# A change to a kernel

A Trainium2 kernel in Tile for eight cores. Each change is traced through the code before it is run; then its result is given, and at the end why.

## The reference

~~~python
import numpy as np
import jax
import jax.numpy as jnp
def _softmax(x, axis=-1):
    return jax.nn.softmax(x, axis=axis)
def _gelu(x):
    return jax.nn.gelu(x, approximate=True)
def _silu(x):
    return jax.nn.silu(x)
def _sigmoid(x):
    return jax.nn.sigmoid(x)
def _layernorm(x, axis=-1, eps=1e-05):
    m = jnp.mean(x, axis=axis, keepdims=True)
    v = jnp.var(x, axis=axis, keepdims=True)
    return (x - m) / jnp.sqrt(v + eps)
def _scatter_add(tgt, idx, src, axis=0):
    return tgt.at[idx].add(src)
def _segment_sum(src, seg, n):
    return jax.ops.segment_sum(src, seg, n)
kernel_name = 'mk_flamingo_gated_d1_seqx_r8_ebb956'
def setup_float32(seed: int=0):
    np.random.seed(seed)
    _w = jnp.asarray
    def _rec_inputs():
        import jax
        import jax.numpy as jnp
        _rk = jax.random.key(0)
        x = -0.0002928 + 1 * jax.random.normal(jax.random.fold_in(_rk, 1), (32, 100, 128), jnp.float32)
        _lenS = 100 - jax.random.randint(jax.random.fold_in(_rk, 7), (32,), 0, max(1, 100 // 4) + 1, jnp.int32)
        _lenS2 = 1444 - jax.random.randint(jax.random.fold_in(_rk, 8), (32,), 0, max(1, 1444 // 4) + 1, jnp.int32)
        _ctx_1024P = jax.random.normal(jax.random.fold_in(_rk, 11), (32, 16, 128), jnp.float32)
        _ctx_1024c = jax.random.dirichlet(jax.random.fold_in(_rk, 511), 0.3 * jnp.ones((16,), jnp.float32), (32, 1444))
        _ctx_1024t = jnp.einsum('bsk,bkd->bsd', _ctx_1024c, _ctx_1024P)
        _ctx_1024t = _ctx_1024t * jax.lax.rsqrt(jnp.mean(jnp.square(_ctx_1024t)) + 1e-12) * 0.953939
        ctx_1024 = -0.000292821 + 1.00034 * (_ctx_1024t + 0.3 * jax.random.normal(jax.random.fold_in(_rk, 611), (32, 1444, 128), jnp.float32))
        _g = jax.random.normal(jax.random.fold_in(_rk, 9001), (2, 1), jnp.float32)
        _g = jnp.sign(_g) * jnp.maximum(jnp.abs(_g), 1.0) + (_g == 0) * 1.0
        g_xattn = _g[0]
        g_ffn = _g[1]
        return (x, ctx_1024, g_xattn, g_ffn)
    x, ctx_1024, g_xattn, g_ffn = _rec_inputs()
    def _L0_xattn_setup():
        import jax, jax.numpy as jnp
        import numpy as np
        HIDDEN = 128
        HEADS = 16
        HEAD_DIM = HIDDEN // HEADS
        SCALE = 1.0 / np.sqrt(HEAD_DIM).astype(np.float32)
        key = jax.random.key(0)
        ks = jax.random.split(key, 8)
        b, t = (2, 256)
        x = jax.random.normal(ks[0], (b, t, HIDDEN), dtype=jnp.float32)
        context = x
        s = 0.02
        Wq = jax.random.normal(ks[1], (HIDDEN, HIDDEN), dtype=jnp.float32) * s
        Wk = jax.random.normal(ks[2], (HIDDEN, HIDDEN), dtype=jnp.float32) * s
        Wv = jax.random.normal(ks[3], (HIDDEN, HIDDEN), dtype=jnp.float32) * s
        Wo = jax.random.normal(ks[4], (HIDDEN, HIDDEN), dtype=jnp.float32) * s
        bo = jnp.zeros((HIDDEN,), dtype=jnp.float32)
        return {'x': x, 'context': context, 'Wq': Wq, 'Wk': Wk, 'Wv': Wv, 'Wo': Wo, 'bo': bo}
    _L0_xattn_all = _L0_xattn_setup()
    _L0_xattn_in = {k: v for k, v in _L0_xattn_all.items() if k in ('Wq', 'Wk', 'Wv', 'Wo', 'bo')}
    del _L0_xattn_all
    def _L0_ffn_setup():
        import jax, jax.numpy as jnp
        import numpy as np
        HIDDEN = 128
        NUM_EXPERTS = 8
        TOP_K = 2
        key = jax.random.key(0)
        k_x, k_r, k_w1, k_w2 = jax.random.split(key, 4)
        x = jax.random.normal(k_x, (4, 256, HIDDEN), dtype=jnp.float32)
        router_w = jax.random.normal(k_r, (NUM_EXPERTS, HIDDEN), dtype=jnp.float32) * HIDDEN ** (-0.5)
        w1 = jax.random.normal(k_w1, (NUM_EXPERTS, HIDDEN, 2 * HIDDEN), dtype=jnp.float32) * HIDDEN ** (-0.5)
        w2 = jax.random.normal(k_w2, (NUM_EXPERTS, 2 * HIDDEN, HIDDEN), dtype=jnp.float32) * (2 * HIDDEN) ** (-0.5)
        return {'x': x, 'router_w': router_w, 'w1': w1, 'w2': w2}
    _L0_ffn_all = _L0_ffn_setup()
    _L0_ffn_in = {k: v for k, v in _L0_ffn_all.items() if k in ('router_w', 'w1', 'w2')}
    del _L0_ffn_all
    return {'x': x, 'ctx_1024': ctx_1024, 'g_xattn': g_xattn, 'g_ffn': g_ffn, 'L0_xattn_Wq': _L0_xattn_in['Wq'], 'L0_xattn_Wk': _L0_xattn_in['Wk'], 'L0_xattn_Wv': _L0_xattn_in['Wv'], 'L0_xattn_Wo': _L0_xattn_in['Wo'], 'L0_xattn_bo': _L0_xattn_in['bo'], 'L0_ffn_router_w': _L0_ffn_in['router_w'], 'L0_ffn_w1': _L0_ffn_in['w1'], 'L0_ffn_w2': _L0_ffn_in['w2']}
def reference_float32(x, ctx_1024, g_xattn, g_ffn, L0_xattn_Wq, L0_xattn_Wk, L0_xattn_Wv, L0_xattn_Wo, L0_xattn_bo, L0_ffn_router_w, L0_ffn_w1, L0_ffn_w2):
    import jax
    import jax.numpy as jnp
    def _L0_xattn_ref(x, context, Wq, Wk, Wv, Wo, bo):
        import jax, jax.numpy as jnp
        import numpy as np
        HIDDEN = 128
        HEADS = 16
        HEAD_DIM = HIDDEN // HEADS
        SCALE = 1.0 / np.sqrt(HEAD_DIM).astype(np.float32)
        b, t, c = x.shape
        kv_t = context.shape[1]
        q = x @ Wq.T
        k = context @ Wk.T
        v = context @ Wv.T
        q = q.reshape(b, t, HEADS, HEAD_DIM).transpose(0, 2, 1, 3)
        k = k.reshape(b, kv_t, HEADS, HEAD_DIM).transpose(0, 2, 1, 3)
        v = v.reshape(b, kv_t, HEADS, HEAD_DIM).transpose(0, 2, 1, 3)
        scores = jnp.einsum('bhqd,bhkd->bhqk', q, k) * SCALE
        causal = jnp.tril(jnp.ones((t, kv_t), dtype=bool))
        scores = jnp.where(causal[None, None, :, :], scores, -jnp.inf)
        probs = jax.nn.softmax(scores, axis=-1)
        y = jnp.einsum('bhqk,bhkd->bhqd', probs, v)
        y = y.transpose(0, 2, 1, 3).reshape(b, t, c)
        return y @ Wo.T + bo
    def _L0_ffn_ref(x, router_w, w1, w2):
        import jax, jax.numpy as jnp
        import numpy as np
        HIDDEN = 128
        NUM_EXPERTS = 8
        TOP_K = 2
        bsz, seq, hidden = x.shape
        tokens = x.reshape(-1, hidden)
        logits = tokens @ router_w.T
        topk_vals, topk_idx = jax.lax.top_k(logits, TOP_K)
        weights = jax.nn.softmax(topk_vals, axis=-1)
        h = jnp.einsum('td,edf->etf', tokens, w1)
        h = jax.nn.gelu(h, approximate=False)
        out_all = jnp.einsum('etf,efd->etd', h, w2)
        out_ted = jnp.transpose(out_all, (1, 0, 2))
        gathered = jnp.take_along_axis(out_ted, topk_idx[:, :, None], axis=1)
        output = jnp.sum(weights[:, :, None] * gathered, axis=1)
        return output.reshape(bsz, seq, hidden)
    x = x + jnp.tanh(g_xattn[0]) * _L0_xattn_ref(_layernorm(x, axis=-1), ctx_1024, L0_xattn_Wq, L0_xattn_Wk, L0_xattn_Wv, L0_xattn_Wo, L0_xattn_bo)
    x = x + jnp.tanh(g_ffn[0]) * _L0_ffn_ref(_layernorm(x, axis=-1), L0_ffn_router_w, L0_ffn_w1, L0_ffn_w2)
    return x
_drawn_inputs = setup_float32
def setup_float32(seed=0):
    import zlib
    import numpy as np
    out = dict(_drawn_inputs(seed))
    spreads = {'L0_xattn_bo': (0.0, 0.1)}
    factors = {'L0_xattn_Wq': 8.0, 'L0_xattn_Wk': 8.0}
    for name, (base, spread) in spreads.items():
        noise = np.random.default_rng([zlib.crc32(name.encode()), seed]).standard_normal(out[name].shape)
        drawn = base * np.exp(spread * noise) if base else spread * noise
        out[name] = jnp.asarray(drawn.astype(out[name].dtype))
    for name, factor in factors.items():
        out[name] = (out[name] * factor).astype(out[name].dtype)
    return out
def setup_inputs():
    return {k: jnp.asarray(v).astype(jnp.bfloat16) for k, v in setup_float32(0).items()}
def reference(**inputs):
    out = reference_float32(**{k: v.astype(jnp.float32) for k, v in inputs.items()})
    return jax.tree.map(lambda v: v.astype(jnp.bfloat16), out)
~~~

## The kernel

This version passes the check below.

~~~python
import numpy as np
from concourse import bass, mybir
F32 = mybir.dt.float32
BF = mybir.dt.bfloat16
ALU = mybir.AluOpType
ACT = mybir.ActivationFunctionType
ENG = mybir.EngineType
CORES = ("core_a", "core_b", "hbm")
NB, T, D, E = 4, 100, 128, 8
NK = 448
def input_shard_spec():
    return {"x": (CORES, None, None), "ctx_1024": (CORES, None, None)}
def kernel(tc, ins, outs):
    nc = tc.nc
    x, ctx, out = ins["x"], ins["ctx_1024"], outs[0]
    SCALE = float(1.0 / np.sqrt(np.float32(8)))
    uid = [0]
    with (
        tc.sbuf_pool(name="sb", bufs=1) as sb,
        tc.psum_pool(name="ps", bufs=1) as ps,
        tc.manual_schedule(engines={ENG.PE, ENG.Activation, ENG.DVE, ENG.Pool, ENG.SP}),
    ):
        def bank(k, shape, dt=F32, nb=1):
            uid[0] += 1
            n = int(np.prod(shape[1:]))
            t = ps.tile(
                [128, nb * (512 if dt == F32 else 1024)], dt, offset=2048 * k, name=f"b{k}_{uid[0]}"
            )
            v = t[0 : shape[0], 0:n]
            if len(shape) == 3:
                v = v.rearrange("p (a b) -> p a b", a=shape[1])
            elif len(shape) == 4:
                v = v.rearrange("p (a b c) -> p a b c", a=shape[1], b=shape[2])
            return v
        def S(shape, dt, nm):
            return sb.tile(shape, dt, name=nm)
        xt = S([T, 2, 2, D], BF, "xt")
        nc.sync.dma_start(
            out=xt[:].rearrange("p h j d -> p h (j d)"),
            in_=x.rearrange("b t d -> (b t d)").rearrange("(h p f) -> p h f", h=2, p=T),
        )
        ct = S([T, 4, D], BF, "ct")
        nc.scalar.dma_start(
            out=ct[:].rearrange("q r d -> q (r d)"),
            in_=ctx[:, 0:T, :].rearrange("b (p r) d -> b p (r d)", r=4),
        )
        wa = {n: S([D, D], BF, "wa" + n) for n in ["Wk", "Wq", "Wv", "Wo"]}
        nc.sync.dma_start(out=wa["Wk"][:], in_=ins["L0_xattn_Wk"][:, :])
        nc.sync.dma_start(out=wa["Wq"][:], in_=ins["L0_xattn_Wq"][:, :])
        nc.scalar.dma_start(out=wa["Wv"][:], in_=ins["L0_xattn_Wv"][:, :])
        gs = S([T, 2], BF, "gs")
        nc.sync.dma_start(out=gs[:, 0:1], in_=ins["g_xattn"][:].partition_broadcast(T))
        nc.sync.dma_start(out=gs[:, 1:2], in_=ins["g_ffn"][:].partition_broadcast(T))
        bo = S([T, D], BF, "bo")
        nc.sync.dma_start(out=bo[:], in_=ins["L0_xattn_bo"][:].partition_broadcast(T))
        rw = S([E, D], BF, "rw")
        nc.sync.dma_start(out=rw[:], in_=ins["L0_ffn_router_w"][:, :])
        nc.sync.dma_start(out=wa["Wo"][:], in_=ins["L0_xattn_Wo"][:, :])
        w1s = S([D, E, 256], BF, "w1s")
        nc.sync.dma_start(out=w1s[:], in_=ins["L0_ffn_w1"].rearrange("e d f -> d e f"))
        w2s = S([128, E, 2, D], BF, "w2s")
        nc.sync.dma_start(
            out=w2s[:].rearrange("p e c d -> p e (c d)"),
            in_=ins["L0_ffn_w2"].rearrange("e (p c) d -> p e (c d)", c=2),
        )
        warm_in = S([128, 512], BF, "warm_in")
        nc.vector.memset(warm_in[:], 0.0)
        def warm(n, k, cols=512):
            w = bank(k, [128, cols])
            for _ in range(n):
                nc.tensor.matmul(w, warm_in[:, 0:128], warm_in[:, 0:cols], start=True, stop=True)
        scr = S([1, 2], F32, "scr")
        nc.vector.memset(scr[:], 0.0)
        nc.scalar.activation(scr[:, 1:2], scr[:, 0:1], ACT.Exp)
        identb = S([128, 128], BF, "identb")
        nc.gpsimd.memset(identb[:], 1.0)
        nc.gpsimd.affine_select(
            identb[:], identb[:], pattern=[[-1, 128]], compare_op=ALU.is_equal, fill=0.0, base=0, channel_multiplier=1
        )
        tri = S([128, 64], BF, "tri")
        nc.vector.memset(tri[:], 1.0)
        for hh in range(2):
            tv = tri[64 * hh : 64 * hh + 64, :]
            nc.gpsimd.affine_select(
                tv, tv, pattern=[[1, 64]], compare_op=ALU.is_ge, fill=0.0, base=0, channel_multiplier=-1
            )
        ntri = S([128, 36], BF, "ntri")
        nc.vector.memset(ntri[:], 0.0)
        for hh in range(2):
            tv = ntri[64 * hh : 64 * hh + 64, :]
            nc.gpsimd.affine_select(
                tv, tv, pattern=[[1, 36]], compare_op=ALU.is_ge, fill=-1e30, base=0, channel_multiplier=-1
            )
        hm3 = S([128, 4, 4], F32, "hm3")
        nc.vector.memset(hm3[:], 1.0)
        nc.gpsimd.affine_select(
            hm3[:], hm3[:], pattern=[[-32, 4], [-8, 4]], compare_op=ALU.is_ge, fill=0.0, base=0, channel_multiplier=1
        )
        nc.gpsimd.affine_select(
            hm3[:], hm3[:], pattern=[[32, 4], [8, 4]], compare_op=ALU.is_ge, fill=0.0, base=7, channel_multiplier=-1
        )
        sts = S([T, 4, 2, 9], F32, "sts")
        nc.vector.memset(sts[:], 0.0)
        nc.vector.memset(sts[:, :, :, 8:9], 128.0 * 1e-5)
        mhalf = S([T, 1], F32, "mhalf")
        nc.vector.memset(mhalf[:], -0.5)
        identf = S([128, 128], F32, "identf")
        nc.vector.tensor_copy(identf[:], identb[:])
        hm = S([128, 4], F32, "hm")
        nc.vector.tensor_reduce(
            hm[:], hm3[:].rearrange("p g j -> p j g"), axis=mybir.AxisListType.X, op=ALU.max
        )
        ctT = S([D, NK], BF, "ctT")
        nc.vector.memset(ctT[:, 400:NK], 0.0)
        vx = S([128, 4, 16, 9], BF, "vx")
        nc.vector.memset(vx[:, :, :, 8:9], 1.0)
        pA = [[S([128, 828], BF, f"pA{h}{g}") for g in range(2)] for h in range(2)]
        pB = [[S([128, 288], BF, f"pB{h}{g}") for g in range(2)] for h in range(2)]
        for h in range(2):
            for g in range(2):
                nc.vector.memset(pA[h][g][:, 800:828], 0.0)
        hTs = [S([128, 2, 428], BF, f"hT{i}") for i in range(3)]
        for i in range(3):
            nc.vector.memset(hTs[i][:, :, 400:428], 0.0)
        def ln_apply(dst, src, mv, rs):
            for j in range(2):
                nc.vector.tensor_scalar(
                    dst[:, j, :], src[:, j, :], mv[:, j, 0:1], rs[:, j : j + 1], ALU.subtract, ALU.mult
                )
        def ln_bn(src, i):
            for j in range(2):
                nc.vector.bn_stats(sts[:, i, j, 0:6], src[:, j, :])
        def ln_agg(i):
            mv = S([T, 2, 2], F32, f"mv{i}")
            for j in range(2):
                nc.vector.bn_aggr(mv[:, j, :], sts[:, i, j, :])
            return mv
        def ln_pow(mv, i):
            rs = S([T, 2], F32, f"rs{i}")
            nc.gpsimd.tensor_tensor(rs[:], mv[:, :, 1], mhalf[:].to_broadcast([T, 2]), ALU.pow)
            return mv, rs
        xc = [S([T, 2, D], BF, f"xc{h}") for h in range(2)]
        def ln_center(h, src, mv):
            for j in range(2):
                nc.vector.tensor_scalar(xc[h][:, j, :], src[:, j, :], mv[:, j, 0:1], None, ALU.subtract)
        def ln_scale(h, dst, rs):
            for j in range(2):
                nc.vector.tensor_scalar(dst[:, j, :], xc[h][:, j, :], rs[:, j : j + 1], None, ALU.mult)
        def wtrans(n, k, eng):
            p = bank(k, [128, D], BF)
            nc.tensor.transpose(p, wa[n][:], identb[:])
            w = S([128, D], BF, n + "T")
            eng(w[:], p)
            return w[:]
        qx = [S([128, 2, 4, T], BF, f"qx{h}") for h in range(2)]
        xn = [S([T, 2, D], BF, f"xn{h}") for h in range(2)]
        def query_T(h, copy):
            px = bank(6, [128, 2, T], BF)
            for j in range(2):
                nc.tensor.transpose(px[:, j, :], xn[h][:, j, :], identb[0:T, 0:T])
            xnT = S([128, 2 * T], BF, f"xnT{h}")
            copy(xnT[:].rearrange("p (t j) -> p j t", j=2), px)
            return xnT
        def q_mm(xnT, k):
            psq = bank(k, [128, 2, T])
            nc.tensor.matmul(psq.rearrange("p b t -> p (b t)"), WqT, xnT[:], start=True, stop=True)
            return psq
        warm(6, 7)
        pst = bank(0, [128, 4, T], BF)
        for r in range(4):
            nc.tensor.transpose(pst[:, r, :], ct[:, r, :], identb[0:T, 0:T])
        nc.scalar.copy(
            ctT[:, 0:400].rearrange("p (b q r) -> p r b q", b=4, r=4), pst.rearrange("p r (b q) -> p r b q", b=4)
        )
        ln_bn(xt[:, 0, :, :], 0)
        ln10 = ln_pow(ln_agg(0), 0)
        ln_bn(xt[:, 1, :, :], 1)
        mv1 = ln_agg(1)
        WkT = wtrans("Wk", 1, nc.vector.tensor_copy)
        ln11 = ln_pow(mv1, 1)
        selg = S([E, 4, 128], BF, "selg")
        nc.gpsimd.memset(selg[:], 1.0)
        nc.gpsimd.affine_select(
            selg[:], selg[:], pattern=[[-1, 4], [0, 128]], compare_op=ALU.is_equal, fill=0.0, base=-4,
            channel_multiplier=1,
        )
        WqT = wtrans("Wq", 2, nc.scalar.copy)
        psk = bank(4, [128, NK])
        nc.tensor.matmul(psk, WkT, ctT[:], start=True, stop=True)
        kT = S([128, NK], BF, "kT")
        nc.scalar.copy(kT[:], psk)
        ln_apply(xn[0], xt[:, 0, :, :], *ln10)
        xnT0 = query_T(0, nc.vector.tensor_copy)
        WvT = wtrans("Wv", 3, nc.scalar.copy)
        ln_apply(xn[1], xt[:, 1, :, :], *ln11)
        rst = S([E, 6], F32, "rst")
        rmv = S([E, 2], F32, "rmv")
        rwc = S([E, D], F32, "rwc")
        rwT = S([D, E], F32, "rwT")
        phg = S([T, 1], F32, "phg")
        warm(1, 7)
        q0a = q_mm(xnT0, 7)
        q0b = q_mm(xnT0, 2)
        psv = bank(5, [128, 2, 2, D])
        for hf in range(2):
            for ab in range(2):
                for bi in range(2):
                    k0 = (2 * hf + bi) * T + 64 * ab
                    nc.tensor.matmul(
                        psv[64 * bi : 64 * bi + 64, hf, ab, :], ctT[:, k0 : k0 + 64], WvT, start=True, stop=True
                    )
        for i in range(2):
            nc.vector.tensor_scalar(qx[0][:, :, i, :], q0a, hm[:, i : i + 1], None, ALU.mult)
        for i in range(2, 4):
            nc.scalar.mul(qx[0][:, :, i, :], q0b, hm[:, i : i + 1])
        xnT1 = query_T(1, nc.vector.tensor_copy)
        nc.vector.bn_stats(rst[:], rw[:])
        tg = S([T, 2], F32, "tg")
        nc.scalar.activation(tg[:], gs[:], ACT.Tanh)
        nc.scalar.copy(vx[:, :, :, 0:8], psv.rearrange("p h a (n d) -> p (h a) n d", d=8))
        def stile(k):
            uid[0] += 1
            return ps.tile([128, 2, 512], F32, offset=2048 * k, name=f"s{uid[0]}")
        def scores(h, gp, which, k):
            s = stile(k)
            for gi in range(2):
                g = 2 * gp + gi
                r = slice(32 * g, 32 * g + 32)
                if which == 1:
                    nc.tensor.matmul(
                        s[:, gi, 0:144].rearrange("p (j t) -> p j t", j=4), identb[:],
                        ntri[:].unsqueeze(1).to_broadcast([128, 4, 36]), start=True, stop=False,
                    )
            for gi in range(2):
                g = 2 * gp + gi
                r = slice(32 * g, 32 * g + 32)
                for bi in range(2):
                    k0 = (2 * h + bi) * T
                    o = slice(64 * bi, 64 * bi + 64)
                    if which == 0:
                        nc.tensor.matmul(
                            s[o, gi, 0:400], kT[r, k0 : k0 + 64],
                            qx[h][r, bi, :, :].rearrange("p j t -> p (j t)"), start=True, stop=True,
                        )
                    else:
                        nc.tensor.matmul(
                            s[o, gi, 0:144], kT[r, k0 + 64 : k0 + 128], qx[h][r, bi, :, 64:T],
                            start=False, stop=True,
                        )
            return s
        def expo(h, gp, which, s):
            n = 400 if which == 0 else 144
            p = (pA if which == 0 else pB)[h][gp]
            nc.scalar.activation(
                p[:, 0 : 2 * n].rearrange("p (g f) -> p g f", g=2), s[:, :, 0:n], ACT.Exp, scale=SCALE
            )
        def mask(h, gp):
            v = pA[h][gp][:, 0:800].rearrange("p (g t) -> p g t", g=8)[:, :, 0:64]
            nc.vector.tensor_tensor(v, v, tri[:].unsqueeze(1).to_broadcast([128, 8, 64]), ALU.mult)
        def pv(h, gp, ab, y):
            for hh in range(8):
                hd = gp * 8 + hh
                for bi in range(2):
                    if ab == 0:
                        rr = slice(64 * bi, 64 * bi + 64)
                        nc.tensor.matmul(
                            y[:, bi, 9 * hd : 9 * hd + 9], pA[h][gp][rr, hh * T : hh * T + 128],
                            vx[rr, 2 * h, hd, :], start=(hd == 0), stop=False,
                        )
                    else:
                        rr = slice(64 * bi, 64 * bi + 36)
                        nc.tensor.matmul(
                            y[64:T, bi, 9 * hd : 9 * hd + 9], pB[h][gp][rr, hh * 36 : hh * 36 + 36],
                            vx[rr, 2 * h + 1, hd, :], start=False, stop=False,
                        )
        def pv_close(h, y):
            for bi in range(2):
                rr = slice(64 * bi, 64 * bi + 64)
                nc.tensor.matmul(
                    y[:, bi, 144:153], pA[h][0][rr, 0:128], vx[rr, 2 * h, 0, :], start=False, stop=True
                )
        rD = S([T, 2, 2, 16], F32, "rD")
        yn = [S([T, 2, D], BF, f"yn{h}") for h in range(2)]
        yT = [S([128, T, 2], BF, f"yT{h}") for h in range(2)]
        x1 = [S([T, 2, D], F32, f"x1{h}") for h in range(2)]
        x2 = [S([T, 2, D], BF, f"x2{h}") for h in range(2)]
        x2T = [S([128, 2, T], BF, f"x2T{h}") for h in range(2)]
        x1F = [S([128, 2, T], F32, f"x1F{h}") for h in range(2)]
        yv = lambda p: p[0:T, :, 0:144].rearrange("p b (h n) -> p b h n", n=9)
        def norm_a(h, pyf):
            nc.vector.reciprocal(rD[:, h, :, :], yv(pyf)[:, :, :, 8])
        def norm_b(h, pyf):
            nc.vector.tensor_tensor(
                yn[h][:].rearrange("p b (n d) -> p b n d", d=8), yv(pyf)[:, :, :, 0:8],
                rD[:, h, :, :].unsqueeze(3).to_broadcast([T, 2, 16, 8]), ALU.mult,
            )
        def y_T(h, k, copy):
            p = bank(k, [128, 2, T], BF)
            for bi in range(2):
                nc.tensor.transpose(p[:, bi, :], yn[h][:, bi, :], identb[0:T, 0:T])
            copy(yT[h][:].rearrange("p t j -> p (t j)"), p.rearrange("p b t -> p (b t)"))
        def wo(h, k):
            p = bank(k, [T, 2, D])
            for j in range(2):
                nc.tensor.matmul(p[:, j, :], yT[h][:, :, j], WoT, start=True, stop=True)
            return p
        def resid(h, p):
            nc.vector.scalar_tensor_tensor(x1[h][:], p, tg[:, 0:1], xb[:, h, :, :], ALU.mult, ALU.add)
        def x1_T(h, k, copy):
            p = bank(k, [128, 2, T])
            for j in range(2):
                nc.tensor.transpose(p[:, j, :], x1[h][:, j, :], identf[0:T, 0:T])
            copy(x1F[h][:], p)
        def x2_T(h, k, copy):
            p = bank(k, [128, 2, T], BF)
            for j in range(2):
                nc.tensor.transpose(p[:, j, :], x2[h][:, j, :], identb[0:T, 0:T])
            copy(x2T[h][:], p)
        rt = [dict(
            m8=S([T, 2, 8], F32, f"m8{h}"), dl=S([T, 2], F32, f"dl{h}"),
            th=S([T, 2], F32, f"th{h}"), s=S([T, 2, E], F32, f"s{h}"), q=S([T, 2, E], F32, f"q{h}"),
        ) for h in range(2)]
        bc = lambda ap: ap.to_broadcast([T, 2, E])
        def logits(h, k):
            lg = bank(k, [T, 2, E])
            for j in range(2):
                nc.tensor.matmul(lg[:, j, :], x1F[h][:, j, :], rwT[:], start=True, stop=True)
            return lg
        def router_a(h, lg, rs):
            r = rt[h]
            for j in range(2):
                nc.vector.max(r["m8"][:, j, :], lg[:, j, :])
            for j in range(2):
                nc.vector.tensor_scalar(
                    r["dl"][:, j : j + 1], r["m8"][:, j, 0:1], r["m8"][:, j, 1:2], rs[:, j : j + 1],
                    ALU.subtract, ALU.mult,
                )
        def router_q(h, lg):
            r = rt[h]
            nc.vector.tensor_tensor(r["s"][:], lg, bc(r["m8"][:, :, 1:2]), ALU.is_ge)
            nc.vector.tensor_tensor(r["q"][:], lg, bc(r["m8"][:, :, 0:1]), ALU.is_equal)
            nc.vector.scalar_tensor_tensor(r["q"][:], r["q"][:], 2.0, r["s"][:], ALU.mult, ALU.subtract)
        def router_pool(h, lg, rs):
            r = rt[h]
            tt = nc.gpsimd.tensor_tensor
            for j in range(2):
                nc.vector.max(r["m8"][:, j, :], lg[:, j, :])
            tt(r["dl"][:], r["m8"][:, :, 0], r["m8"][:, :, 1], ALU.subtract)
            tt(r["dl"][:], r["dl"][:], rs[:], ALU.mult)
            nc.vector.tensor_tensor(r["s"][:], lg, bc(r["m8"][:, :, 1:2]), ALU.is_ge)
            nc.vector.tensor_tensor(r["q"][:], lg, bc(r["m8"][:, :, 0:1]), ALU.is_equal)
            tt(r["q"][:], r["q"][:], r["q"][:], ALU.add)
            tt(r["q"][:], r["q"][:], r["s"][:], ALU.subtract)
        def router_pool2(h):
            r = rt[h]
            tt = nc.gpsimd.tensor_tensor
            tt(r["q"][:], r["q"][:], bc(r["th"][:].unsqueeze(2)), ALU.mult)
            tt(wg[h][:], r["q"][:], r["s"][:], ALU.add)
        def router_b(h):
            r = rt[h]
            nc.scalar.activation(r["th"][:], r["dl"][:], ACT.Tanh, scale=0.5)
        wg = [S([T, 2, E], F32, f"wg{h}") for h in range(2)]
        def router_c(h):
            r = rt[h]
            for j in range(2):
                nc.vector.scalar_tensor_tensor(
                    wg[h][:, j, :], r["q"][:, j, :], r["th"][:, j : j + 1], r["s"][:, j, :], ALU.mult, ALU.add
                )
        wgT = S([E, 2 * T], BF, "wgT")
        gb = S([128, 4, 200], BF, "gb")
        def gate_T(k, copy):
            p = bank(k, [E, 2, T])
            for j in range(2):
                nc.tensor.transpose(p[:, j, :], wg[1][:, j, :], identf[0:T, 0:T])
            copy(wgT[:], p.rearrange("p j t -> p (j t)"))
        def gate_bc(i, k, copy):
            p = bank(k, [128, 2, 200])
            for e in range(2):
                nc.tensor.matmul(p[:, e, :], selg[:, 2 * i + e, :], wgT[:], start=True, stop=True)
            copy(gb[:, 2 * i : 2 * i + 2, :], p)
        def mm1(h, ep):
            p = stile(2 * (ep % 2))
            for ei in range(2):
                for c in range(2):
                    nc.tensor.matmul(
                        p[:, ei, c * 200 : c * 200 + 200],
                        w1s[:, 2 * ep + ei, :].rearrange("p (f c) -> p c f", c=2)[:, c, :],
                        x2T[h][:].rearrange("p j t -> p (j t)"),
                        start=True, stop=True,
                    )
            return p
        def gelu(u, p):
            nc.scalar.activation(hTs[u % 3][:, :, 0:400], p[:, :, 0:400], ACT.Gelu)
        def gate(u, i, n):
            v = hTs[u % 3][:, i % 2 : i % 2 + n, 0:400].rearrange("p e (c t) -> p e c t", c=2)
            g = gb[:, i : i + n, :].unsqueeze(2).to_broadcast([128, n, 2, 200])
            nc.vector.tensor_tensor(v, v, g, ALU.mult)
        def mm2g(u, pa, i):
            h, ep = units[u]
            for c in range(2):
                for j in range(2):
                    o = c * 200 + j * T
                    nc.tensor.matmul(
                        pa[:, j, :], hTs[u % 3][:, i, o : o + 128], w2s[:, 2 * ep + i, c, :],
                        start=False, stop=(u == 7 and i == 1 and c == 1 and j == 1),
                    )
        def mm2(u):
            h, ep = units[u]
            p = bank(4 + u % 2, [128, 2, 2, D])
            for ei in range(2):
                for j in range(2):
                    for c in range(2):
                        o = c * 200 + j * T
                        nc.tensor.matmul(
                            p[:, ei, j, :], hTs[u % 3][:, ei, o : o + 128], w2s[:, 2 * ep + ei, c, :],
                            start=(c == 0), stop=(c == 1),
                        )
            return p
        prod = [S([T, 2, 2, D], BF, f"prod{i}") for i in range(3)]
        ob = [S([T, 256], BF, f"ob{h}") for h in range(2)]
        def comb(u, p):
            h, ep = units[u]
            w = wg[h][:, :, 2 * ep : 2 * ep + 2].rearrange("p j e -> p e j").unsqueeze(3)
            nc.vector.tensor_tensor(prod[u % 3][:], p[0:T], w.to_broadcast([T, 2, 2, D]), ALU.mult)
        def acc(u, pa):
            for ei in range(2):
                nc.tensor.matmul(
                    pa.rearrange("p j d -> p (j d)"), identb[0:T, :],
                    prod[u % 3][:, ei, :, :].rearrange("p j d -> p (j d)"),
                    start=(u % 4 == 0 and ei == 0), stop=(u == 3 and ei == 1),
                )
        def final(h, pa):
            nc.vector.scalar_tensor_tensor(
                ob[h][:].rearrange("p (j d) -> p j d", j=2), pa[0:T], phg[:], x1[h][:], ALU.mult, ALU.add
            )
        every = S([T, 2, 8, 256], BF, "every")
        def send(h):
            ev = every[:, h, :, :]
            with tc.collective(replica_groups=[list(range(8))], shared_outs=[ev], sems=1) as cc:
                (recv,) = cc.sems
                inc = cc.remote_dma_broadcast_einops(ev, ob[h][:], remote_sem=recv, repeat="R p f -> S p R f")
                cc.wait_inc(recv, inc, acquire=[ev])
            dst = out.rearrange("b t d -> (b t d)").rearrange("(r h p f) -> h p r f", r=8, h=2, p=T)
            nc.sync.dma_start(out=dst[h], in_=ev)
        warm(2, 3)
        a00 = scores(0, 0, 0, 0)
        expo(0, 0, 0, a00)
        a01 = scores(0, 1, 0, 2)
        expo(0, 1, 0, a01)
        q1 = q_mm(xnT1, 7)
        qs1 = S([128, 2, T], BF, "qs1")
        nc.vector.tensor_copy(qs1[:], q1)
        b00 = scores(0, 0, 1, 4)
        expo(0, 0, 1, b00)
        for i in range(4):
            nc.vector.tensor_scalar(qx[1][:, :, i, :], qs1[:], hm[:, i : i + 1], None, ALU.mult)
        warm(2, 6)
        b01 = scores(0, 1, 1, 0)
        expo(0, 1, 1, b01)
        pwo = bank(6, [128, D], BF)
        nc.tensor.transpose(pwo, wa["Wo"][:], identb[:])
        mask(0, 0)
        WoTt = S([128, D], BF, "WoT")
        WoT = WoTt[:]
        nc.vector.tensor_copy(WoT, pwo)
        mask(0, 1)
        bt = S([T, D], F32, "bt")
        xb = S([T, 2, 2, D], F32, "xb")
        nc.gpsimd.tensor_scalar(bt[:], bo[:], tg[:, 0:1], None, ALU.mult)
        nc.gpsimd.tensor_tensor(
            xb[:].rearrange("p h j d -> p (h j) d"), bt[:].unsqueeze(1).to_broadcast([T, 4, D]),
            xt[:].rearrange("p h j d -> p (h j) d"), ALU.add,
        )
        a10 = scores(1, 0, 0, 2)
        expo(1, 0, 0, a10)
        a11 = scores(1, 1, 0, 4)
        expo(1, 1, 0, a11)
        y0 = stile(6)
        pv(0, 0, 0, y0)
        pv(0, 1, 0, y0)
        pv(0, 0, 1, y0)
        pv(0, 1, 1, y0)
        pv_close(0, y0)
        b10 = scores(1, 0, 1, 0)
        expo(1, 0, 1, b10)
        b11 = scores(1, 1, 1, 2)
        expo(1, 1, 1, b11)
        nc.vector.bn_aggr(rmv[:], rst[:])
        nc.vector.tensor_scalar(phg[:], tg[:, 1:2], 0.5, None, ALU.mult)
        nc.vector.tensor_scalar(rwc[:], rw[:], rmv[:, 0:1], None, ALU.subtract)
        mask(1, 0)
        norm_a(0, y0)
        norm_b(0, y0)
        mask(1, 1)
        y_T(0, 7, nc.vector.tensor_copy)
        nc.scalar.activation(scr[:, 1:2], scr[:, 0:1], ACT.Gelu)
        y1 = stile(4)
        pv(1, 0, 0, y1)
        psr = bank(6, [128, E])
        nc.tensor.transpose(psr, rwc[:], identf[0:E, 0:E])
        nc.vector.tensor_copy(rwT[:], psr)
        o0 = wo(0, 0)
        resid(0, o0)
        pv(1, 1, 0, y1)
        pv(1, 0, 1, y1)
        x1_T(0, 7, nc.scalar.copy)
        pv(1, 1, 1, y1)
        pv_close(1, y1)
        ln_bn(x1[0], 2)
        mv20 = ln_agg(2)
        mv20, rs20 = ln_pow(mv20, 2)
        nm20 = S([T, 2], F32, "nm20")
        nc.vector.tensor_scalar(nm20[:], mv20[:, :, 0], -1.0, None, ALU.mult)
        for j in range(2):
            nc.scalar.activation(xc[0][:, j, :], x1[0][:, j, :], ACT.Identity, bias=nm20[:, j : j + 1])
        norm_a(1, y1)
        norm_b(1, y1)
        lg0 = logits(0, 3)
        y_T(1, 1, nc.scalar.copy)
        ln_scale(0, x2[0], rs20)
        x2_T(0, 6, nc.scalar.copy)
        o1 = wo(1, 5)
        router_a(0, lg0, rs20)
        router_b(0)
        router_q(0, lg0)
        units = [(h, ep) for h in range(2) for ep in range(4)]
        pH = {}
        pH[0] = mm1(*units[0])
        gelu(0, pH[0])
        resid(1, o1)
        router_c(0)
        pH[1] = mm1(*units[1])
        gelu(1, pH[1])
        ln_bn(x1[1], 3)
        mv21 = ln_agg(3)
        mv21, rs21 = ln_pow(mv21, 3)
        x1_T(1, 7, nc.vector.tensor_copy)
        pa = [ps.tile([128, 2, D], F32, offset=2048 * (6 + h), name=f"pa{h}")[:] for h in range(2)]
        pW = {}
        pH[2] = mm1(*units[2])
        gelu(2, pH[2])
        pW[0] = mm2(0)
        ln_apply(x2[1], x1[1], mv21, rs21)
        comb(0, pW[0])
        pH[3] = mm1(*units[3])
        lg1 = logits(1, 6)
        lgs = S([T, 2, E], F32, "lgs")
        nc.scalar.copy(lgs[:], lg1)
        gelu(3, pH[3])
        x2_T(1, 7, nc.scalar.copy)
        router_pool(1, lgs, rs21)
        pW[1] = mm2(1)
        comb(1, pW[1])
        pH[4] = mm1(*units[4])
        gelu(4, pH[4])
        router_b(1)
        router_pool2(1)
        acc(0, pa[0])
        pW[2] = mm2(2)
        comb(2, pW[2])
        pH[5] = mm1(*units[5])
        gelu(5, pH[5])
        acc(1, pa[0])
        gate_T(7, nc.scalar.copy)
        pW[3] = mm2(3)
        comb(3, pW[3])
        pH[6] = mm1(*units[6])
        gate_bc(0, 7, nc.scalar.copy)
        gelu(6, pH[6])
        acc(2, pa[0])
        pW[4] = mm2(4)
        comb(4, pW[4])
        acc(3, pa[0])
        final(0, pa[0])
        send(0)
        pH[7] = mm1(*units[7])
        g7 = lambda i: nc.scalar.activation(hTs[1][:, i, 0:400], pH[7][:, i, 0:400], ACT.Gelu)
        gate_bc(1, 7, nc.scalar.copy)
        g7(0)
        g7(1)
        pW[5] = mm2(5)
        gate(6, 0, 2)
        comb(5, pW[5])
        acc(4, pa[1])
        for i in range(2):
            mm2g(6, pa[1], i)
        gate(7, 2, 1)
        mm2g(7, pa[1], 0)
        acc(5, pa[1])
        gate(7, 3, 1)
        mm2g(7, pa[1], 1)
        final(1, pa[1])
        send(1)
~~~

## The check

Each version is built for the chip and then run in the instruction-level simulator with its race detector on. The run must end, and the outputs must be finite and agree with the reference within bounds. A version can fail by a data race, a semaphore race, a deadlock, NaN or inf, wrong values, a read of memory that it has not written, or a refusal by the build. The simulator fills memory that was never written with NaN and refuses most reads of bytes that still belong to an earlier tile. Tile gives a tile its slot at its first write; tiles of one tag take their slots in the order in which the code first writes them, while other ready work may be reordered; a deadlock over slots is found when the kernel is built.

## Change 1, to the kernel above

~~~diff
--- before.py
+++ after.py
@@ -119,8 +119,8 @@
         for h in range(2):
             for g in range(2):
                 nc.vector.memset(pA[h][g][:, 800:828], 0.0)
-        hTs = [S([128, 2, 428], BF, f"hT{i}") for i in range(3)]
-        for i in range(3):
+        hTs = [S([128, 2, 428], BF, f"hT{i}") for i in range(4)]
+        for i in range(4):
             nc.vector.memset(hTs[i][:, :, 400:428], 0.0)
         def ln_apply(dst, src, mv, rs):
             for j in range(2):
@@ -390,9 +390,9 @@
                     )
             return p
         def gelu(u, p):
-            nc.scalar.activation(hTs[u % 3][:, :, 0:400], p[:, :, 0:400], ACT.Gelu)
+            nc.scalar.activation(hTs[u % 4][:, :, 0:400], p[:, :, 0:400], ACT.Gelu)
         def gate(u, i, n):
-            v = hTs[u % 3][:, i % 2 : i % 2 + n, 0:400].rearrange("p e (c t) -> p e c t", c=2)
+            v = hTs[u % 4][:, i % 2 : i % 2 + n, 0:400].rearrange("p e (c t) -> p e c t", c=2)
             g = gb[:, i : i + n, :].unsqueeze(2).to_broadcast([128, n, 2, 200])
             nc.vector.tensor_tensor(v, v, g, ALU.mult)
         def mm2g(u, pa, i):
@@ -401,7 +401,7 @@
                 for j in range(2):
                     o = c * 200 + j * T
                     nc.tensor.matmul(
-                        pa[:, j, :], hTs[u % 3][:, i, o : o + 128], w2s[:, 2 * ep + i, c, :],
+                        pa[:, j, :], hTs[u % 4][:, i, o : o + 128], w2s[:, 2 * ep + i, c, :],
                         start=False, stop=(u == 7 and i == 1 and c == 1 and j == 1),
                     )
         def mm2(u):
@@ -412,7 +412,7 @@
                     for c in range(2):
                         o = c * 200 + j * T
                         nc.tensor.matmul(
-                            p[:, ei, j, :], hTs[u % 3][:, ei, o : o + 128], w2s[:, 2 * ep + ei, c, :],
+                            p[:, ei, j, :], hTs[u % 4][:, ei, o : o + 128], w2s[:, 2 * ep + ei, c, :],
                             start=(c == 0), stop=(c == 1),
                         )
             return p
@@ -539,48 +539,48 @@
         pW = {}
         pH[2] = mm1(*units[2])
         gelu(2, pH[2])
+        ln_apply(x2[1], x1[1], mv21, rs21)
+        pH[3] = mm1(*units[3])
+        gelu(3, pH[3])
         pW[0] = mm2(0)
-        ln_apply(x2[1], x1[1], mv21, rs21)
+        x2_T(1, 7, nc.vector.tensor_copy)
         comb(0, pW[0])
-        pH[3] = mm1(*units[3])
         lg1 = logits(1, 6)
         lgs = S([T, 2, E], F32, "lgs")
         nc.scalar.copy(lgs[:], lg1)
-        gelu(3, pH[3])
-        x2_T(1, 7, nc.scalar.copy)
+        pH[4] = mm1(*units[4])
+        gelu(4, pH[4])
         router_pool(1, lgs, rs21)
+        router_b(1)
+        router_pool2(1)
         pW[1] = mm2(1)
         comb(1, pW[1])
-        pH[4] = mm1(*units[4])
-        gelu(4, pH[4])
-        router_b(1)
-        router_pool2(1)
+        pH[5] = mm1(*units[5])
+        gelu(5, pH[5])
         acc(0, pa[0])
+        pH[6] = mm1(*units[6])
+        gelu(6, pH[6])
         pW[2] = mm2(2)
         comb(2, pW[2])
-        pH[5] = mm1(*units[5])
-        gelu(5, pH[5])
-        acc(1, pa[0])
         gate_T(7, nc.scalar.copy)
+        pH[7] = mm1(*units[7])
+        gelu(7, pH[7])
         pW[3] = mm2(3)
         comb(3, pW[3])
-        pH[6] = mm1(*units[6])
         gate_bc(0, 7, nc.scalar.copy)
-        gelu(6, pH[6])
-        acc(2, pa[0])
+        acc(1, pa[0])
         pW[4] = mm2(4)
         comb(4, pW[4])
+        acc(2, pa[0])
         acc(3, pa[0])
         final(0, pa[0])
         send(0)
-        pH[7] = mm1(*units[7])
-        g7 = lambda i: nc.scalar.activation(hTs[1][:, i, 0:400], pH[7][:, i, 0:400], ACT.Gelu)
         gate_bc(1, 7, nc.scalar.copy)
-        g7(0)
-        g7(1)
         pW[5] = mm2(5)
+        for ei in range(2):
+            for j in range(2):
+                nc.scalar.mul(prod[2][:, ei, j, :], pW[5][0:T, ei, j, :], wg[1][:, j, 2 + ei : 3 + ei])
         gate(6, 0, 2)
-        comb(5, pW[5])
         acc(4, pa[1])
         for i in range(2):
             mm2g(6, pa[1], i)
~~~

### Trace

1. The hunks in order.
 - Hunk 1: `hTs` grows from three to four tiles of `[128, 2, 428]` BF, and the pad memset loop follows.
 - Hunks 2 to 4: `gelu`, `gate`, `mm2g` and `mm2` index `hTs[u % 4]` instead of `hTs[u % 3]`.
 - Hunk 5 (the tail): `ln_apply(x2[1], ...)` and `mm1`/`gelu` of unit 3 move before `mm2(0)`. `x2_T(1, 7, ...)` copies with DVE. `router_b(1)`/`router_pool2(1)` move before `mm2(1)`. `mm1`/`gelu` of units 6 and 7 move before `mm2(2)` and `mm2(3)`. `acc(1)` and `acc(2)` move later. `g7` goes, and `comb(5, pW[5])` becomes four `nc.scalar.mul` into `prod[2]`. Banks touched: 0 to 3 (`mm1`), 4 and 5 (`mm2`), 6 and 7 (`pa`, `lg1`, `x2_T`, `gate_T`, `gate_bc`).

2. Hunk 1. The added tile costs 2*428*2 = 1712 bytes per partition, a small growth. The loop `for i in range(4)` writes columns 400:428 of all four tiles. `mm2` reads `o : o + 128` with largest `o` = 200+100 = 300, so up to 428. Columns 0:400 come from `gelu` and the rest from the memset. No unwritten byte is read.

3. Rotation of `hTs` with modulus 4: units 0 and 4 use slot 0, 1 and 5 slot 1, 2 and 6 slot 2, 3 and 7 slot 3. Question: is every slot consumed by `mm2(u)` before `gelu(u + 4)` writes it?
 - Slot 0: `gelu(0, pH[0])`, then `pW[0] = mm2(0)`, then `gelu(4, pH[4])`. The read comes first.
 - Slot 1: `gelu(1, pH[1])`, then `pW[1] = mm2(1)`, then `gelu(5, pH[5])`. The read comes first.
 - Slot 2: `gelu(2, pH[2])`; then, after `acc(0, pa[0])`, the new order is `pH[6] = mm1(*units[6])`, `gelu(6, pH[6])`, `pW[2] = mm2(2)`. The write of unit 6 comes before the read of unit 2.
 - Slot 3: `gelu(3, pH[3])`, then `gelu(7, pH[7])`, then `pW[3] = mm2(3)`. The overwrite comes first again.

4. What slots 2 and 3 hold at those reads. `units[2]` is (0, 2) and `units[6]` is (1, 2); `units[3]` is (0, 3) and `units[7]` is (1, 3). `mm2(2)` therefore multiplies the hidden activations of token half 1 for experts 4 and 5 by `w2s[:, 4..5]`, and `comb(2, pW[2])` weights the product with `wg[0]`, the gates of half 0. `mm2(3)` does the same for experts 6 and 7. The hidden values of half 0 for experts 4 to 7 are lost before any use.

5. Could this be a race instead? Dependencies follow the traced order of accesses. `gelu(6)` is traced before `mm2(2)`, so `mm2(2)` becomes a read after write that waits for `gelu(6)`. `gelu(2)` and `gelu(6)` are both ScalarE writes, tracked as a write after write. The later `gate(6, 0, 2)` on DVE is a write after the read by `mm2(2)` and is tracked too. The accesses are ordered, only in the wrong order for the data, so the result is deterministic and finite.

6. Could it be a deadlock? `mm1` of unit 6 writes banks 0 and 1, which `gelu(4)` has read earlier; unit 7 writes banks 2 and 3 after `gelu(5)`. `gelu(6)` needs `mm1` of unit 6, and `mm2(2)` on PE needs that earlier ScalarE work and, for bank 4, the earlier `comb(0)`. No later instruction is needed by an earlier one.

7. `x2T[1]` for unit 4: `ln_apply(x2[1], ...)` follows `ln_pow`, then `x2_T(1, 7, nc.vector.tensor_copy)` fills `x2T[1]` before `pH[4]`. DVE may read PSUM and write BF to SBUF. Bank 7 was used by `x1_T(1, 7, ...)`, whose copy into `x1F[1]` is traced before, and `pa[1]` is first written at `acc(4, pa[1])`. This closes.

8. `logits(1, 6)` uses bank 6, whose earlier user `x2_T(0, 6, ...)` has been copied out. `lg1` is copied to `lgs` before `acc(0, pa[0])` first writes `pa[0]` there. `router_pool` fills `dl`, `q` and `s`, `router_b(1)` fills `th`, `router_pool2(1)` fills `wg[1]`; `gate_T` reads it later. The Pool operands are all SBUF tiles.

9. `prod` with modulus 3. `comb(3)` writes `prod[0]` after `acc(0)`. `comb(4)` writes `prod[1]`, and `acc(1, pa[0])` stands before it. The new muls write `prod[2]` after `acc(2, pa[0])`. `acc(3, pa[0])` still finds unit 3 in `prod[0]`. The accumulation order 0, 1, 2, 3 keeps `start` at unit 0 and `stop` at unit 3, and the first matmul sets the has_written bits anew in bank 6, as the Trainium skill's PSUM page describes.

10. The replaced `comb(5)`: unit 5 is (1, 1), whose weights are `wg[1][:, :, 2:4]`. The new scalar `wg[1][:, j, 2 + ei : 3 + ei]` matches for `ei` 0 and 1, with a `[T, 1]` F32 operand, PSUM input and BF SBUF output on ScalarE. The shapes `[100, 128]` agree. `acc(5)` reads `prod[5 % 3]` = `prod[2]`, the same tile.

11. Gates of units 6 and 7. `gate_bc(0, 7, ...)` and `gate_bc(1, 7, ...)` precede their `gate` calls; `gate(6, 0, 2)` scales slot 2 and `gate(7, 2, 1)` slot 3, both holding half 1 as intended. Half 1 is right, so the damage is confined to half 0.

12. Size of the error. Top-2 of eight experts leaves a token free of experts 4 to 7 only if both picks fall in 0 to 3, so most tokens of half 0 carry a wrong expert term. The gate satisfies |tanh(g)| >= tanh(1), about 0.76, so the wrong term is not damped to rounding size. `final(0, pa[0])` puts it into `ob[0]`, and `send(0)` copies it to the output.

13. Weighing. The certain fault, on every schedule, is `gelu(6, pH[6])` before `mm2(2)` and `gelu(7, pH[7])` before `mm2(3)` with four slots. The other places close without a race, hang, unwritten read or illegal operand. The forecast is a run that ends with finite but wrong values in the first half of the tokens.

Verdict before the run: it gives wrong values (chance of passing: 3 in 100).

### Result

The version gave wrong values.

~~~text
AssertionError: relative error 2.639199e-01 > 2e-2
assert 0.26391987311507176 < 0.02
~~~

## Trying a fix

Steps 3, 4 and 13 found this fault: the relative error 2.639199e-01 > 2e-2 is finite damage from units 6 and 7 overwriting units 2 and 3 in `hTs[u % 4]`. A repair can give those pairs distinct slots; a fifth slot keeps the early `mm1` and `gelu` calls.

~~~diff
--- before.py
+++ after.py
@@ -120,6 +120,6 @@
             for g in range(2):
                 nc.vector.memset(pA[h][g][:, 800:828], 0.0)
-        hTs = [S([128, 2, 428], BF, f"hT{i}") for i in range(4)]
-        for i in range(4):
+        hTs = [S([128, 2, 428], BF, f"hT{i}") for i in range(5)]
+        for i in range(5):
             nc.vector.memset(hTs[i][:, :, 400:428], 0.0)
         def ln_apply(dst, src, mv, rs):
@@ -391,7 +391,7 @@
             return p
         def gelu(u, p):
-            nc.scalar.activation(hTs[u % 4][:, :, 0:400], p[:, :, 0:400], ACT.Gelu)
+            nc.scalar.activation(hTs[u % 5][:, :, 0:400], p[:, :, 0:400], ACT.Gelu)
         def gate(u, i, n):
-            v = hTs[u % 4][:, i % 2 : i % 2 + n, 0:400].rearrange("p e (c t) -> p e c t", c=2)
+            v = hTs[u % 5][:, i % 2 : i % 2 + n, 0:400].rearrange("p e (c t) -> p e c t", c=2)
             g = gb[:, i : i + n, :].unsqueeze(2).to_broadcast([128, n, 2, 200])
             nc.vector.tensor_tensor(v, v, g, ALU.mult)
@@ -402,5 +402,5 @@
                     o = c * 200 + j * T
                     nc.tensor.matmul(
-                        pa[:, j, :], hTs[u % 4][:, i, o : o + 128], w2s[:, 2 * ep + i, c, :],
+                        pa[:, j, :], hTs[u % 5][:, i, o : o + 128], w2s[:, 2 * ep + i, c, :],
                         start=False, stop=(u == 7 and i == 1 and c == 1 and j == 1),
                     )
@@ -413,5 +413,5 @@
                         o = c * 200 + j * T
                         nc.tensor.matmul(
-                            p[:, ei, j, :], hTs[u % 4][:, ei, o : o + 128], w2s[:, 2 * ep + ei, c, :],
+                            p[:, ei, j, :], hTs[u % 5][:, ei, o : o + 128], w2s[:, 2 * ep + ei, c, :],
                             start=(c == 0), stop=(c == 1),
                         )
~~~

With modulus 5 only units 0 and 5, 1 and 6, 2 and 7 share a slot. `mm2(0)`, `mm2(1)` and `mm2(2)` each precede the later `gelu`, and units 3 and 4 have slots alone. All five pads are zeroed. The added tile costs 1712 bytes per partition, a small risk. The `prod` rotation and PSUM banks are unchanged and close in the trace, so a second hidden fault is the main remaining doubt. Chance of passing: 93 in 100.

The patched version passed the check.

The run confirms that five tiles cure the overwrite with the whole reordered tail in place; the patched version was not run on a chip. It adds no order and gives up no part of the change, only 1712 more bytes per partition. No hunk of the tail was tested alone. Another place to mend would be the issue order: `mm2(2)` before `gelu(6, pH[6])` and `mm2(3)` before `gelu(7, pH[7])`, at the cost of the earlier `gelu` calls.

## Why change 1 failed

The rule comes from the code: a tile must be read for unit u before the unit that shares it is written. In the original kernel every `mm2(u)` preceded the GELU of unit u + 3, for instance `mm2(2)` before `gelu(5, pH[5])` and `mm2(3)` before `gelu(6, pH[6])`, so three tiles with `u % 3` were enough.

A chip would compute the same wrong products, as the code orders them; not run.

The trace in hindsight. The forecast of the trace was right. Step 3 decided it, by tabulating each tile's write against the pending read, and step 4 named the data lost. Step 5 rested on Tile's dependency tracking, and the message is a value error, as it expected. The patched version keeps the rest of the moved tail, so the doubts about bank 7, the DVE copy in `x2_T`, `prod[2]` and the four `nc.scalar.mul` are settled for the check, for the tail taken together.

To carry over. When a software pipeline's producers are moved earlier, or its consumers later, over a rotating set of buffers, list for each unit the last read of its buffer and the write by the unit that shares the index, and count how many units are live at once.
